# A change to a kernel

A Trainium2 kernel in Tile. Each change is traced through the code before it is run; then its result is given, and at the end why.

## The inputs

From the reference program:

~~~python
kernel_name = 'mk_decoder_preln_d2_seqx_r8_54b733'
~~~

The reference program's inputs, by name, type and shape:

~~~text
x: float32 [64, 64, 128]
ctx_1024: float32 [64, 64, 128]
mask_1x1xSxS2_bk0: bool [1, 1, 64, 64]
L0_attn_w_dw: float32 [128, 3]
L0_attn_w_pw: float32 [128, 128]
L0_attn_w_qkv: float32 [384, 128]
L0_attn_w_o: float32 [128, 128]
L0_attn_w_gate: float32 [128, 128]
L0_attn_b_gate: float32 [128]
L0_attn_ln_g: float32 [128]
L0_attn_ln_b: float32 [128]
L0_attn_w_moe_gate: float32 [4, 128]
L0_attn_w1: float32 [4, 512, 128]
L0_attn_b1: float32 [4, 512]
L0_attn_w2: float32 [4, 128, 512]
L0_attn_b2: float32 [4, 128]
L0_xattn_g1: float32 [128]
L0_xattn_b1: float32 [128]
L0_xattn_g2: float32 [128]
L0_xattn_b2: float32 [128]
L0_xattn_Wq: float32 [128, 1024]
L0_xattn_Wkv: float32 [128, 2048]
L0_xattn_Wout: float32 [1024, 128]
L0_ffn_router_w: float32 [8, 128]
L0_ffn_rg: float32 [8, 128, 512]
L0_ffn_ru: float32 [8, 128, 512]
L0_ffn_rd: float32 [8, 512, 128]
L0_ffn_sg: float32 [128, 1024]
L0_ffn_su: float32 [128, 1024]
L0_ffn_sd: float32 [1024, 128]
L1_attn_Wq: float32 [128, 128]
L1_attn_bq: float32 [128]
L1_attn_Wk: float32 [128, 128]
L1_attn_bk: float32 [128]
L1_attn_Wv: float32 [128, 128]
L1_attn_bv: float32 [128]
L1_attn_Wo: float32 [128, 128]
L1_attn_bo: float32 [128]
L1_xattn_Wq: float32 [128, 1024]
L1_xattn_Wk: float32 [128, 1024]
L1_xattn_Wv: float32 [128, 1024]
L1_xattn_Wo: float32 [1024, 128]
L1_xattn_rel_bias: float32 [16, 32]
L1_ffn_router_w: float32 [8, 128]
L1_ffn_router_b: float32 [8]
L1_ffn_expert_w: float32 [8, 128, 128]
L1_ffn_expert_b: float32 [8, 128]
~~~

## The kernel

This version passes the check below. Parts that the changes do not touch are left out, as marked.

~~~python
from contextlib import ExitStack
import concourse.bass as bass
import concourse.tile as tile
from concourse import mybir
from concourse._compat import with_exitstack
F32 = mybir.dt.float32
I32 = mybir.dt.int32
U8 = mybir.dt.uint8
AF = mybir.ActivationFunctionType
ALU = mybir.AluOpType
AX = mybir.AxisListType.X
PSUM = bass.MemoryType.PSUM
DRAM = bass.MemoryType.DRAM
P = 128
D = 128
# ... lines 16 to 22 left out
NEG = -1.0e38
E0 = 4
E1 = 8
CAP = max(int(1.25 * NTOK / E1), 1)
NSLOT = E1 * CAP
C_ID, C_BT, C_ST, C_ONE = 0, 128, 256, 384
C_COS, C_SIN, C_CAUS, C_HM, C_BM = 512, 520, 528, 592, 608
C_REV, C_SLOT, C_TRASH, C_MHALF = 610, 618, 626, 658
C_N = 662
A_DW, A_LNG, A_LNB, A_MG, A_B1 = 0, 3, 4, 5, 9
A_PW, A_QK, A_V, A_O, A_G = 25, 153, 665, 793, 921
A_N = 1049
R_BG, R_B2 = 0, 128
R_N = 640
R1_BV, R1_BO, R1_RB, R1_EB = 0, 128, 256, 264
R1_N = 1288
L_BQ, L_BK, L_RW, L_Q, L_K, L_V, L_O = 0, 1, 2, 10, 138, 266, 394
L_N = 522
@with_exitstack
def decoder(ctx: ExitStack, tc: tile.TileContext, io: dict, out: bass.AP):
    nc = tc.nc
    fixed = [False]
    def in_order(ins):
        return tc.keep_in_program_order(ins) if fixed[0] else ins
    def mm(*args, **kwargs):
        return in_order(nc.tensor.matmul(*args, **kwargs))
    def transpose(*args):
        return in_order(nc.tensor.transpose(*args))
    def behind_all(engine):
        last = next(i for i in reversed(nc.cur_bb.bb.instructions) if i.engine == engine)
        return tc.issue_after(last)
    class Kept:
        def __init__(self, engine):
            self.engine = engine
        def __getattr__(self, name):
            return lambda *args, **kwargs: in_order(getattr(self.engine, name)(*args, **kwargs))
    class Engines:
        def pin(self):
            self.vector, self.scalar, self.gpsimd = Kept(nc.vector), Kept(nc.scalar), Kept(nc.gpsimd)
        def unpin(self):
            self.vector, self.scalar, self.gpsimd = nc.vector, nc.scalar, nc.gpsimd
    eng = Engines()
    eng.unpin()
    class Group:
        pass
    todo = {}
    def at(slot, place, f, *args):
        todo.setdefault((slot, place), []).append((f, args))
    def run_todo():
        fixed[0] = True
        for key in sorted(todo):
            for f, args in todo[key]:
                f(*args)
        fixed[0] = False
        todo.clear()
    const = ctx.enter_context(tc.tile_pool(name="const", bufs=1))
    resid = ctx.enter_context(tc.tile_pool(name="resid", bufs=1))
    dram = ctx.enter_context(tc.tile_pool(name="dram", bufs=1, space=DRAM))
    cst = const.tile([P, C_N], F32, tag="cst", name="cst")
    nc.sync.dma_start(out=cst, in_=io["cst"])
    ident = cst[:, C_ID : C_ID + P]
    ones = cst[:, C_ONE : C_ONE + P]
    ones_row = cst[0:1, C_ONE : C_ONE + P]
    x_in = io["x"].rearrange("(g i b) s d -> g (b s) i d", g=NG, i=TG)
    c_in = io["ctx"].rearrange("(g i b) s d -> g (b s) i d", g=NG, i=TG)
    o_out = out.rearrange("(g i b) s d -> g (b s) i d", g=NG, i=TG)
    xres = [resid.tile([P, TG, D], F32, tag=f"x{g}", name=f"x{g}") for g in range(NG)]
    sidx = resid.tile([P, NG * TG, 2], I32, tag="sidx", name="sidx")
    gidx = resid.tile([P, NG * TG, 2], I32, tag="gidx", name="gidx")
    wtop = resid.tile([P, NG * TG, 2], F32, tag="wtop", name="wtop")
    xg_dram = dram.tile([NSLOT, D], F32, tag="xg", name="xg_dram")
    y_dram = dram.tile([NSLOT + 1, D], F32, tag="yd", name="y_dram")
    banks = {}
    def psum_pool(stack, name, turns=False, **bufs):
        assert sum(bufs.values()) == 8
        banks.clear()
        banks.update(bufs, turns=turns, pool=stack.enter_context(tc.tile_pool(name=name, bufs=2, space=PSUM)))
    def psum(tag, shape, name):
        if not banks["turns"]:
            return banks["pool"].tile(shape, F32, tag=tag, name=name, bufs=banks[tag])
# ... lines 103 to 108 stand in the diff
        mv = pool.tile([P, TG, 2], F32, tag="mv", name=f"mv_{nm}", bufs=4)[:, 0:n]
        for i in range(n):
            eng.vector.bn_stats(out=st[:, i, :], in_=src[:, i, :])
            eng.vector.bn_aggr(out=mv[:, i, :], in_=st[:, i, :])
        return mv
    def inv_sqrt(pool, v, eps, nm):
        n = v.shape[1]
        ve = pool.tile([P, TG], F32, tag="ve", name=f"ve_{nm}")[:, 0:n]
        eng.vector.tensor_scalar(ve, v, eps, None, ALU.add)
        r = pool.tile([P, TG], F32, tag="rs", name=f"rs_{nm}", bufs=6)[:, 0:n]
        eng.gpsimd.tensor_tensor(out=r, in0=ve, in1=cst[:, C_MHALF : C_MHALF + n], op=ALU.pow)
        return r
    def var_after(pool, v, r, nm):
        v2 = pool.tile([P, TG], F32, tag="v2", name=f"v2_{nm}")
        eng.vector.tensor_tensor(out=v2, in0=r, in1=r, op=ALU.mult)
        eng.vector.tensor_tensor(out=v2, in0=v2, in1=v, op=ALU.mult)
        return v2
    def normalise(dst, src, mv, r):
        for i in range(src.shape[1]):
            eng.vector.tensor_scalar(
                dst[:, i, :], src[:, i, :], mv[:, i, 0:1], r[:, i : i + 1], ALU.subtract, ALU.mult
            )
    def transpose4(src, nm):
        n = min(src.shape[1], TG)
        pt = psum(next(t for t in ("tp", "bank", "mm") if t in banks), [P, TG, P], f"pt_{nm}")[:, 0:n]
        for i in range(n):
            transpose(pt[:, i, :], src[:, i, :], ident)
        return pt
    def bcast(ap, n):
        return ap.unsqueeze(2).to_broadcast([ap.shape[0], ap.shape[1], n])
    def mid(ap, n):
        return ap.unsqueeze(1).to_broadcast([ap.shape[0], n, ap.shape[1]])
    def split_b(pt):
        return pt.rearrange("p i t -> p (i t)").rearrange("p (b t) -> p b t", b=8)
    def glu(dst, w_g, w_u, c, rhs, n, pool, nm):
        pg = psum("sc", [P, n], f"gg_{nm}")
        mm(pg, lhsT=w_g[:, c * P : (c + 1) * P], rhs=rhs, start=True, stop=True)
        pu = psum("mm", [P, n], f"gu_{nm}")
        mm(pu, lhsT=w_u[:, c * P : (c + 1) * P], rhs=rhs, start=True, stop=True)
        th = pool.tile([P, n], F32, tag="th", name=f"gth_{nm}")
        nc.scalar.activation(th, pg, AF.Tanh, scale=0.5)
        nc.vector.scalar_tensor_tensor(th, th, 1.0, pg, ALU.add, ALU.mult)
        nc.vector.tensor_tensor(out=dst, in0=th, in1=pu, op=ALU.mult)
    def first_max(pool, e, mx, n, nm):
        t = e.shape[1]
        eq = pool.tile([P, TG, n], F32, tag="fm_eq", name=f"eq_{nm}")[:, 0:t]
        eng.vector.tensor_tensor(out=eq, in0=e, in1=bcast(mx, n), op=ALU.is_equal)
        eng.vector.tensor_tensor(out=eq, in0=eq, in1=mid(cst[:, C_REV : C_REV + n], t), op=ALU.mult)
        m2 = pool.tile([P, TG], F32, tag="fm_m2", name=f"m2_{nm}")[:, 0:t]
        eng.vector.tensor_reduce(out=m2, in_=eq, axis=AX, op=ALU.max)
        oh = pool.tile([P, TG, n], F32, tag="fm_oh", name=f"oh_{nm}", bufs=4)[:, 0:t]
        eng.vector.tensor_tensor(out=oh, in0=eq, in1=bcast(m2, n), op=ALU.is_equal)
        return oh
    def exp_shifted(pool, lg, n, nm):
        t = lg.shape[1]
        mx = pool.tile([P, TG], F32, tag="es_mx", name=f"mx_{nm}")[:, 0:t]
        eng.vector.tensor_reduce(out=mx, in_=lg, axis=AX, op=ALU.max)
        e = pool.tile([P, TG, n], F32, tag="es_e", name=f"e_{nm}")[:, 0:t]
        eng.vector.tensor_tensor(out=e, in0=lg, in1=bcast(mx, n), op=ALU.subtract)
        eng.scalar.activation(e, e, AF.Exp)
        return e
    wp1 = ctx.enter_context(tc.tile_pool(name="w1", bufs=1))
    layer0 = ctx.enter_context(ExitStack())
    wp0 = layer0.enter_context(tc.tile_pool(name="w0", bufs=1))
    pa = ExitStack()
    wpa = pa.enter_context(tc.tile_pool(name="w0a", bufs=1))
    def load(pool, shape, nm, src, dtype=F32):
        t = pool.tile(shape, dtype, tag=nm, name=nm, bufs=1)
        nc.sync.dma_start(out=t, in_=src)
        return t
    wqk = wp0.tile([P, 16, D], F32, tag="wqk", name="wqk")
    wvo = wp0.tile([P, 16, D], F32, tag="wvo", name="wvo")
    nc.sync.dma_start(out=xres[0], in_=x_in[0])
    wa = load(wpa, [P, A_N], "wa", io["wa"])
    onehot = load(wp1, [32, 2 * S - 1], "onehot", io["onehot"])
    relb = load(wp1, [32, 16], "relb", io["relb"])
    bg = load(wpa, [P, 1], "bg", io["rows"][0, R_BG : R_BG + D].rearrange("(p o) -> p o", o=1))
    b2 = load(wpa, [E0, D], "b2", io["rows"][0, R_B2 : R_B2 + E0 * D].rearrange("(e d) -> e d", d=D))
    mk8 = wp1.tile([P, S], U8, tag="mk8", name="mk8")
    for u in range(2):
# ... lines 189 to 191 left out
    with pa:
# ... lines 193 to 234 left out
        V.tensor_reduce(
            out=hm4, in_=cst[:, C_HM : C_HM + 16].rearrange("p (r c) -> p c r", c=4), axis=AX, op=ALU.add
        )
        bt = cst[:, C_BT : C_BT + P]
# ... lines 239 to 241 left out
        for k, col in enumerate((C_COS, C_SIN)):
            tab = once([P, 16, 8], f"tab{k}")
            V.tensor_copy(tab, mid(cst[:, col : col + 8], 16))
            pt = psum("mm", [P, P], f"rot{k}")
            nc.tensor.transpose(pt, tab.rearrange("p h d -> p (h d)"), ident)
# ... lines 247 to 398 left out
        def out_rows(s):
            x4 = xres[s.g]
            x2 = psum("mm", [P, TG, P], f"x2_{s.g}")
            for i in range(TG):
                transpose(x2[:, i, :], s.x2T[:, i, :], ident)
# ... lines 404 to 428 left out
        def moe_shares(s):
            pw = psum("mm", [E0, TG, P], f"gwT_{s.g}")
            for i in range(TG):
                transpose(pw[:, i, :], s.gw[:, i, :], ident)
            s.gwT = sm.tile([E0, TG, P], F32, tag="gwT", name=f"gwT_{s.g}")
            A.copy(s.gwT, pw)
# ... lines 435 to 504 left out
        def fold(nm, c4):
            dst, left, right = folds[nm]
            pw = [psum("mm", [P, 4, D], f"w{nm}_{c4}_{hh}") for hh in range(2)]
            for c in range(4):
                for hh in range(2):
                    hs = slice(S * hh, S * hh + S)
                    mm(
                        pw[hh][:, c, :],
# ... lines 513 to 517 left out
            for hh in range(2):
                d4 = dst[:, 8 * c4 : 8 * c4 + 8, :].rearrange("p (c e) d -> p e c d", e=2)[:, hh]
                if hh:
                    V.tensor_copy(d4, pw[hh])
                else:
                    A.copy(d4, pw[hh])
# ... lines 524 to 763 left out
    with ExitStack() as pa:
# ... lines 765 to 899 left out
            s.before = sm.tile([P, TG, E1], F32, tag="before", name=f"before_{g}")
# ... lines 901 to 908 left out
        def ffn_places(s):
# ... lines 910 to 912 left out
            mm(pp, lhsT=cst[:, C_ST : C_ST + P], rhs=s.msk, start=True, stop=False)
# ... lines 914 to 917 left out
            nc.vector.tensor_tensor(
                out=sl, in0=pp, in1=mid(cst[:, C_SLOT : C_SLOT + E1], TG), op=ALU.add
            )
            tr = cst[:, C_TRASH + TG * g : C_TRASH + TG * g + TG]
# ... lines 922 to 1001 left out
    with ExitStack() as pb:
# ... lines 1003 to 1007 left out
        for ex in range(E1):
# ... lines 1009 to 1021 left out
            nc.tensor.transpose(pt, xe[:, 4, :], ident)
# ... lines 1023 to 1045 left out
    with ExitStack() as pc:
        psum_pool(pc, "psC", turns=True, bank=8)
# ... lines 1048 to 1063 left out
        caus = mid(cst[:, C_CAUS : C_CAUS + S], 4)
# ... lines 1065 to 1149 left out
        def attn_queries(s):
            pq = psum("bank", [P, 512], f"aq_{s.g}")
# ... lines 1152 to 1154 left out
        def attn_keys(s):
            s.pk = psum("bank", [P, 512], f"ak_{s.g}")
# ... lines 1157 to 1165 left out
        def attn_v(s):
            pv = psum("bank", [P, 8, 8, 8], f"av_{s.g}")
# ... lines 1168 to 1182 left out
        def attn_scores(s, i):
            psc = [psum("bank", [P, 4, S], f"asc_{s.g}_{i}_{r}") for r in range(4)]
# ... lines 1185 to 1207 left out
        def attn_sums(s, i):
            py = psum("bank", [P, 8, 2, 9], f"apy_{s.g}_{i}")
# ... lines 1210 to 1230 left out
        def attn_out(s):
            po = psum("bank", [P, TG, D], f"apo_{s.g}")
# ... lines 1233 to 1243 left out
        def project(s, nm, k):
# ... lines 1245 to 1250 left out
            for c in (4 * c4, 4 * c4 + 2):
                pq = psum("bank", [P, 2, 256], f"x{nm}_{s.g}_{hf}_{c}")
# ... lines 1253 to 1261 left out
        def cross_v(s, i, j):
            if i not in s.v:
                s.v[i] = big.tile([P, 16, S], F32, tag="v", name=f"v_{s.g}_{i}", bufs=5)
            pq = psum("bank", [P, 8, S], f"xv_{s.g}_{i}_{j}")
# ... lines 1266 to 1273 left out
        def cross_scores(s, i):
            qT, kT = s.proj["qT", i // 2], s.proj["kT", i // 2]
            psc = [psum("bank", [P, 4, P], f"xsc_{s.g}_{i}_{hh}") for hh in range(2)]
# ... lines 1277 to 1302 left out
        def cross_sums(s, i):
            pa = [psum("bank", [P, 2, 2, 2, S], f"xav_{s.g}_{i}_{b}") for b in range(2)]
# ... lines 1305 to 1320 left out
        def cross_out(s, i):
            x4 = xres[s.g]
            pz = psum("bank", [P, D], f"xz_{s.g}_{i}")
# ... lines 1324 to 1336 left out
        def ffn_logits(f):
            g, hT, n = f"{f.g}{f.i}", f.hT["e"], f.n
            pl = psum("bank", [P, TG, E1], f"el_{g}")[:, 0:n]
# ... lines 1340 to 1354 left out
        def ffn_shares(f):
            po = psum("bank", [E1, TG, P], f"oht_{f.g}_{f.i}")[:, 0 : f.n]
            for i in range(f.n):
                transpose(po[:, i, :], f.oh[:, i, :], ident)
            f.ohT = sm.tile([E1, TG, P], F32, tag="ohT", name=f"ohT_{f.g}_{f.i}")[:, 0 : f.n]
            A.copy(f.ohT, po)
        def ffn_bias(f):
            pb = psum("bank", [P, TG, D], f"eb_{f.g}_{f.i}")[:, 0 : f.n]
# ... lines 1363 to 1366 left out
        def ffn_experts(f, i, j):
            f.pe = psum("bank", [P, 4, D], f"ey_{f.g}_{f.i}_{i}_{j}")
# ... lines 1369 to 1440 left out
            (-2.05, 2, 7, attn_sums, 3),
            (-1.69, 2, 7, attn_out_features),
            (-1.48, 1, 6, cross_v, 0, 1),
            (-1.36, 2, 7, attn_out),
            (-1.3, 1, 6, cross_v, 1, 0),
            (-1.27, 2, 7, project, "kT", 1),
            (-1.21, 2, 7, cross_norm),
            (-1.15, 2, 7, norm_shift, "x"),
            (-0.82, 2, 7, norm_rows, "x"),
            (-0.76, 2, 7, by_feature, "x"),
            (-0.58, 2, 7, project, "qT", 0),
            (0.03, 1, 6, project, "qT", 1),
            (0.18, 1, 6, cross_scores, 0),
            (0.36, 1, 6, cross_exp, 0),
            (0.48, 1, 6, cross_whole, 0),
            (0.63, 1, 6, cross_scores, 1),
            (0.69, 1, 6, project, "qT", 2),
            (0.78, 1, 6, cross_keys, 0, 0),
            (1.02, 1, 6, project, "qT", 3),
            (1.35, 1, 6, cross_keys, 0, 1),
            (1.38, 1, 6, cross_exp, 1),
            (1.44, 1, 6, cross_whole, 1),
            (1.65, 1, 6, cross_scores, 2),
            (2.01, 1, 6, cross_v, 2, 1),
            (2.1, 1, 6, cross_v, 1, 1),
            (2.25, 1, 6, cross_exp, 2),
            (2.28, 1, 6, cross_v, 2, 0),
            (2.37, 1, 6, cross_keys, 1, 1),
            (2.4, 1, 6, cross_whole, 2),
            (2.43, 1, 6, cross_keys, 1, 0),
            (2.46, 1, 6, cross_scores, 3),
            (2.49, 1, 6, cross_sums, 0),
            (2.55, 1, 6, cross_keys, 2, 0),
            (2.58, 1, 6, cross_exp, 3),
            (2.61, 1, 6, cross_whole, 3),
            (2.76, 1, 6, cross_sums, 1),
            (2.82, 1, 6, cross_v, 3, 0),
            (2.91, 1, 6, cross_out, 0),
            (3.06, 1, 6, cross_out, 1),
            (3.27, 1, 6, cross_keys, 2, 1),
            (3.33, 1, 6, cross_v, 3, 1),
            (3.36, 1, 6, cross_sums, 2),
            (3.45, 1, 6, cross_out, 2),
            (4.12, 0, 5, cross_keys, 3, 0),
            (4.15, 0, 5, cross_keys, 3, 1),
            (4.21, 0, 5, cross_sums, 3),
            (4.39, 0, 5, cross_out, 3),
        ):
            for g in range(lo, hi + 1):
                at(0, round(TG * g + when, 4), f, who[g], *args)
        for when, lo, hi, f, *args in (
            (2.94, 1, 6, ffn_sums, 0),
            (3.15, 1, 6, ffn_sums, 1),
            (4.0, 1, 6, ffn_sums, 2),
            (4.42, 0, 5, ffn_sums, 3),
            (4.45, 0, 5, norm_root, "e"),
            (4.6, 0, 5, norm_shift, "e"),
            (4.81, 0, 5, norm_rows, "e"),
            (5.71, 0, 5, by_feature, "e"),
            (5.89, 0, 5, ffn_logits),
            (5.98, 0, 5, ffn_experts, 0, 0),
            (6.04, 0, 5, ffn_experts, 0, 1),
            (6.07, 0, 5, ffn_choice),
            (6.13, 0, 5, ffn_shares),
            (6.19, 0, 5, ffn_add, 0, 0),
            (6.34, 0, 5, ffn_add, 0, 1),
            (6.97, 0, 5, ffn_experts, 1, 0),
            (7.0, 0, 5, ffn_add, 1, 0),
            (7.09, 0, 5, ffn_bias),
            (7.51, 0, 5, ffn_experts, 1, 1),
            (7.54, 0, 5, ffn_add, 1, 1),
            (8.33, 0, 4, ffn_experts, 2, 0),
            (8.57, 0, 4, ffn_add, 2, 0),
            (8.87, 0, 4, ffn_experts, 2, 1),
            (8.96, 0, 4, ffn_add, 2, 1),
            (9.2, 0, 4, ffn_experts, 3, 0),
            (9.32, 0, 4, ffn_add, 3, 0),
            (9.41, 0, 4, ffn_experts, 3, 1),
            (9.59, 0, 4, ffn_add, 3, 1),
        ):
# ... lines 1521 to 1526 stand in the diff
            (1.447, 0, combine, 1),
            (1.448, 0, fetch, 2),
            (1.449, 0, cross_v, 1, 1),
            (1.45, 0, fetch, 0),
            (1.451, 0, combine, 0),
            (1.452, 1, cross_load),
            (1.453, 0, fetch, 3),
            (1.454, 0, project, "kT", 0),
            (1.455, 0, combine, 2),
            (1.456, 0, cross_v, 3, 0),
            (1.457, 1, fetch, 2),
            (1.458, 1, project, "kT", 2),
            (1.459, 0, combine, 3),
            (1.46, 0, cross_v, 3, 1),
            (1.461, 0, norm_root, "a"),
            (1.462, 0, norm_shift, "a"),
            (1.463, 1, project, "kT", 1),
            (1.464, 0, project, "kT", 1),
            (1.465, 1, fetch, 0),
            (1.466, 0, norm_rows, "a"),
            (1.467, 0, by_feature, "a"),
            (1.468, 1, fetch, 3),
            (1.469, 1, fetch, 1),
            (1.47, 1, combine, 0),
            (1.471, 2, fetch, 2),
            (1.472, None, clear, 0),
            (1.473, 0, cross_v, 1, 0),
            (1.474, 1, combine, 3),
            (1.475, 0, attn_keys),
            (1.476, 0, attn_masked, (0,)),
            (1.477, 1, combine, 2),
            (1.478, 1, combine, 1),
            (1.479, 0, attn_masked, (3,)),
            (1.48, 1, norm_root, "a"),
            (1.481, 0, attn_masked, (1,)),
            (1.482, 0, attn_queries),
            (1.483, 0, attn_masked, (2,)),
            (1.484, 1, project, "kT", 0),
            (1.485, 0, attn_scores, 0),
            (1.486, 1, norm_shift, "a"),
            (1.487, 0, cross_v, 0, 1),
            (1.488, 0, attn_v),
            (1.489, 1, norm_rows, "a"),
            (1.49, 0, attn_scores, 2),
            (1.491, 0, attn_scores, 1),
            (1.492, 0, attn_exp, 0),
            (1.493, 1, by_feature, "a"),
            (1.494, 0, attn_keys_first, 0, 0),
            (1.495, 0, attn_keys_first, 0, 1),
            (1.496, 0, attn_exp, 2),
            (1.497, 1, attn_queries),
            (1.498, 0, attn_scores, 3),
            (1.499, 0, attn_keys_first, 2, 0),
            (1.5, 0, attn_sums, 0),
            (1.501, 0, attn_exp, 1),
            (1.502, 2, fetch, 0),
            (1.503, 0, attn_keys_first, 2, 1),
            (1.504, 0, attn_keys_first, 1, 0),
            (1.505, 0, attn_keys_first, 1, 1),
            (1.506, 0, attn_exp, 3),
            (1.507, 0, attn_bias),
            (1.508, 2, fetch, 1),
            (1.509, 0, attn_sums, 2),
            (1.51, 1, attn_keys),
            (1.511, 0, attn_keys_first, 3, 0),
            (1.512, 0, attn_keys_first, 3, 1),
            (1.513, 1, attn_masked, (3,)),
            (1.514, 0, attn_sums, 1),
            (1.515, 0, attn_sums, 3),
            (1.516, 1, attn_masked, (1,)),
            (1.517, 1, attn_masked, (2,)),
            (1.518, 0, attn_out_features),
            (1.519, 1, attn_bias),
            (1.52, None, clear, 1),
            (1.521, 0, cross_v, 2, 0),
            (1.522, 1, attn_masked, (0,)),
            (1.523, 0, attn_out),
            (1.524, 0, cross_norm),
            (1.525, 0, norm_shift, "x"),
            (1.526, 2, fetch, 3),
# ... lines 1607 to 1707 left out
            (4.435, 3, norm_shift, "a"),
            (4.56, 2, attn_sums, 1),
            (4.58, 3, norm_rows, "a"),
            (25.005, 7, project, "kT", 3),
            (25.53, 7, cross_v, 1, 1),
            (26.955, 6, cross_keys, 3, 1),
            (26.985, 6, cross_keys, 3, 0),
            (27.21, 7, cross_v, 1, 0),
            (27.426, 7, project, "qT", 1),
            (27.432, 6, cross_sums, 3),
            (27.438, 7, cross_scores, 0),
            (27.444, 7, cross_exp, 0),
            (27.465, 7, cross_scores, 1),
            (27.48, 6, cross_out, 3),
            (27.495, (5, 0), ffn_experts, 3, 0),
            (27.52, 7, cross_whole, 0),
            (27.53, (5, 0), ffn_add, 3, 0),
            (27.6167, (5, 0), ffn_experts, 2, 0),
            (27.6933, 7, cross_v, 0, 0),
            (27.77, 7, project, "qT", 2),
            (27.8467, (5, 0), ffn_add, 2, 0),
            (27.9233, (6, 0), ffn_sums, 3),
            (28.001, (6, 0), norm_root, "e"),
            (28.002, 7, cross_exp, 1),
            (28.003, (6, 0), norm_shift, "e"),
            (28.004, 7, cross_v, 0, 1),
            (28.005, 7, project, "qT", 3),
            (28.006, 7, cross_keys, 0, 1),
            (28.007, 7, cross_whole, 1),
            (28.008, 7, cross_keys, 0, 0),
            (28.009, 7, cross_scores, 2),
            (28.01, (6, 0), norm_rows, "e"),
            (28.011, 7, cross_scores, 3),
            (28.012, 7, cross_keys, 1, 0),
            (28.013, (6, 0), by_feature, "e"),
            (28.014, 7, cross_keys, 1, 1),
            (28.015, 7, cross_sums, 0),
            (28.016, 7, cross_exp, 2),
            (28.017, (6, 0), ffn_logits),
            (28.018, 7, cross_sums, 1),
            (28.019, 7, cross_whole, 2),
            (28.02, (6, 0), ffn_choice),
            (28.021, 7, cross_out, 0),
            (28.022, (5, 0), ffn_experts, 2, 1),
            (28.023, (7, 0), ffn_sums, 0),
            (28.024, (5, 0), ffn_add, 2, 1),
            (28.025, (7, 0), norm_root, "e"),
            (28.026, 7, cross_out, 1),
            (28.027, 7, cross_keys, 2, 0),
            (28.028, 7, cross_exp, 3),
            (28.029, (6, 0), ffn_experts, 1, 0),
            (28.03, 7, cross_v, 2, 0),
            (28.031, (7, 1), ffn_sums, 0),
            (28.032, (7, 1), norm_root, "e"),
            (28.033, 7, cross_keys, 2, 1),
            (28.034, (6, 0), ffn_add, 1, 0),
            (28.035, 7, cross_v, 2, 1),
            (28.036, 7, cross_whole, 3),
            (28.037, (7, 0), norm_shift, "e"),
            (28.038, (6, 0), ffn_experts, 1, 1),
            (28.039, (7, 0), norm_rows, "e"),
            (28.04, (7, 1), norm_shift, "e"),
            (28.041, (5, 0), ffn_experts, 3, 1),
            (28.042, (7, 0), by_feature, "e"),
            (28.043, (6, 0), ffn_add, 1, 1),
            (28.044, (6, 0), ffn_experts, 0, 0),
            (28.045, (5, 0), ffn_add, 3, 1),
            (28.046, (7, 1), norm_rows, "e"),
            (28.047, (7, 0), ffn_logits),
            (28.048, 7, cross_sums, 2),
            (28.049, 7, cross_v, 3, 0),
            (28.05, (7, 0), ffn_choice),
            (28.051, (7, 1), by_feature, "e"),
            (28.052, (6, 0), ffn_experts, 2, 0),
            (28.053, (6, 0), ffn_add, 0, 0),
            (28.054, (6, 0), ffn_add, 2, 0),
            (28.055, 7, cross_out, 2),
            (28.056, (7, 2), ffn_sums, 0),
            (28.057, (7, 2), norm_root, "e"),
            (28.058, (7, 0), ffn_shares),
# ... lines 1788 to 1793 stand in the diff
            (28.065, 7, cross_keys, 3, 0),
            (28.066, (6, 0), ffn_shares),
            (28.067, (7, 0), ffn_experts, 0, 0),
# ... lines 1797 to 1802 stand in the diff
            (28.074, (7, 2), norm_rows, "e"),
            (28.075, (7, 2), by_feature, "e"),
            (28.076, (6, 0), ffn_bias),
# ... lines 1806 to 1811 stand in the diff
            (28.083, 7, cross_out, 3),
            (28.084, (7, 2), ffn_shares),
            (28.085, (7, 3), ffn_sums, 0),
# ... lines 1815 to 1820 stand in the diff
            (28.092, (7, 1), ffn_experts, 0, 0),
            (28.093, (7, 3), by_feature, "e"),
            (28.094, (6, 0), ffn_add, 3, 1),
# ... lines 1824 to 1829 stand in the diff
            (28.101, (7, 3), ffn_choice),
            (28.102, (7, 1), ffn_experts, 0, 1),
            (28.103, (7, 3), ffn_shares),
# ... lines 1833 to 1838 stand in the diff
            (28.11, (7, 3), ffn_add, 0, 1),
        ):
            at(0, when, f, *([] if w is None else [who[w]]), *args)
        run_todo()
        eng.unpin()
def _constants():
    import numpy as np
    f = np.float32
    p = np.arange(P)
    c = np.zeros((P, C_N), f)
    c[:, C_ID : C_ID + P] = np.eye(P)
    same = (p[:, None] // S) == (p[None, :] // S)
    c[:, C_BT : C_BT + P] = (p[:, None] <= p[None, :]) & same
    c[:, C_ST : C_ST + P] = p[:, None] < p[None, :]
    c[:, C_ONE : C_ONE + P] = 1.0
    inv = f(1.0) / f(10000.0) ** (np.arange(0, 8, 2, dtype=f) / f(8))
    th = (p % S).astype(f)[:, None] * inv[None, :]
    c[:, C_COS : C_COS + 8] = np.repeat(np.cos(th), 2, axis=1)
    c[:, C_SIN : C_SIN + 8 : 2] = -np.sin(th)
    c[:, C_SIN + 1 : C_SIN + 8 : 2] = np.sin(th)
    c[:, C_CAUS : C_CAUS + S] = np.where(np.arange(S)[None, :] <= (p % S)[:, None], 0.0, NEG)
    c[:, C_HM : C_HM + 16] = (p[:, None] // 8) == np.arange(16)[None, :]
    c[:, C_BM : C_BM + 2] = (p[:, None] // S) == np.arange(2)[None, :]
    c[:, C_REV : C_REV + 8] = 8 - np.arange(8)
    c[:, C_SLOT : C_SLOT + 8] = CAP * np.arange(8)
    c[:, C_TRASH : C_TRASH + 32] = NSLOT + P * np.arange(32)[None, :] + p[:, None]
    c[:, C_MHALF : C_MHALF + 4] = -0.5
    d = np.maximum(np.arange(127) - 63, 0)
    safe = np.maximum(d, 1).astype(f)
    large = 16 + (np.log(safe / f(16)) / np.log(f(8)) * f(16)).astype(np.int32)
    bucket = np.where(d < 16, d, np.minimum(large, 31))
    oh = (np.arange(32)[:, None] == bucket[None, :]).astype(f)
    return c, oh
def kernel(**inputs):
    import numpy as np
    import concourse.bacc as bacc
    from concourse.bass_utils import run_bass_kernel_spmd as run
    def a(name):
        return np.asarray(inputs[name])
    def c(v):
        return np.ascontiguousarray(v)
    cst, onehot = _constants()
    swap = np.arange(P) ^ 1
    qkv = a("L0_attn_w_qkv")
    q, k, v = qkv[0:P], qkv[P : 2 * P], qkv[2 * P :]
    wa = np.concatenate(
        [
            a("L0_attn_w_dw"),
            a("L0_attn_ln_g")[:, None],
            a("L0_attn_ln_b")[:, None],
            a("L0_attn_w_moe_gate").T,
            a("L0_attn_b1").reshape(16, P).T,
            a("L0_attn_w_pw").T,
            q.T,
            k.T,
            q[swap].T,
            k[swap].T,
            v.T,
            a("L0_attn_w_o").T,
            a("L0_attn_w_gate").T,
        ],
        axis=1,
    )
    rows = np.concatenate(
        [
            a("L0_attn_b_gate"),
            a("L0_attn_b2").reshape(-1),
        ]
    )[None, :]
    rows1 = np.concatenate(
        [a("L1_attn_bv"), a("L1_attn_bo"), a("L1_ffn_router_b"), a("L1_ffn_expert_b").reshape(-1)]
    )[None, :]
    wl = np.concatenate(
        [a("L1_attn_bq")[:, None], a("L1_attn_bk")[:, None], a("L1_ffn_router_w").T]
        + [a(f"L1_attn_{n}") for n in ("Wq", "Wk", "Wv", "Wo")],
        axis=1,
    )
    wo = a("L1_xattn_Wo").reshape(2, 2, 2, 2, S, D).transpose(2, 4, 0, 3, 1, 5).reshape(P, 8, D)
    relb = a("L1_xattn_rel_bias").reshape(2, 4, 2, 32).transpose(3, 0, 2, 1).reshape(32, 16)
    arrays = {
        "cst": cst,
# ... lines 1920 to 1959 left out
~~~

## The check

Each version is built for the chip and then run in the instruction-level simulator with its race detector on. The run must end, and the outputs must be finite and agree with the reference within bounds. A version can fail by a data race, a semaphore race, a deadlock, NaN or inf, wrong values, a read of memory that it has not written, or a refusal by the build. The simulator fills memory that was never written with NaN and refuses most reads of bytes that still belong to an earlier tile. Tile gives a tile its slot at its first write; tiles of one tag take their slots in the order in which the code first writes them, while other ready work may be reordered; a deadlock over slots is found when the kernel is built. The race detector takes semaphore waits and drains, with what follows from them, as order. Queue order serves between TensorE's matmuls and transposes, except in the row-tile case below; on another engine it does not order a compute instruction's write after an earlier compute instruction's read, whatever the distance. It also counts as data races, when nothing orders them, two engines on one PSUM bank and 32-partition quadrant, reads included; two matmuls from different row tiles of one tiling mode into one bank and quadrant; and two Pool instructions in which different Q7 cores both read or both write the same 16 partitions, the cores being counted from each operand's start partition. A wait on an engine's compute instruction covers its earlier compute instructions. Most reads of SBUF or PSUM bytes last written under another tensor's name are refused, padding included.

## Change 1, to the kernel above

~~~diff
--- before.py
+++ after.py
@@ -103,6 +103,10 @@
         turn = banks.get((tag, "next"), 0)
         banks[tag, "next"] = turn + 1
         return banks["pool"].tile(shape, F32, tag=f"{tag}{turn % banks[tag]}", name=name, bufs=1)
+    def warm(n):
+        pw = psum("bank", [P, 512], "warm")
+        for _ in range(n):
+            mm(pw, lhsT=ident, rhs=cst[:, 0:512], start=True, stop=True)
     def ln_stats(pool, src, nm):
         n = src.shape[1]
         st = pool.tile([P, TG, 6], F32, tag="st", name=f"st_{nm}")
@@ -1521,6 +1525,20 @@
             for g in range(lo, hi + 1):
                 at(0, round(TG * g + when, 4), f, who[g, 0], *args)
         for when, w, f, *args in (
+            (-100.14, None, warm, 2),
+            (-100.13, None, warm, 2),
+            (-100.12, None, warm, 2),
+            (-100.11, None, warm, 2),
+            (-100.1, None, warm, 2),
+            (-100.09, None, warm, 2),
+            (-100.08, None, warm, 2),
+            (-100.07, None, warm, 2),
+            (-100.06, None, warm, 2),
+            (-100.05, None, warm, 2),
+            (-100.04, None, warm, 2),
+            (-100.03, None, warm, 2),
+            (-100.02, None, warm, 2),
+            (-100.01, None, warm, 2),
             (1.444, 0, fetch, 1),
             (1.445, 0, cross_load),
             (1.446, 0, project, "kT", 3),
@@ -1788,6 +1806,7 @@
             (28.059, (6, 0), ffn_experts, 0, 1),
             (28.06, (7, 1), ffn_logits),
             (28.061, (6, 0), ffn_add, 0, 1),
+            (28.0615, None, warm, 2),
             (28.062, 7, cross_v, 3, 1),
             (28.063, (7, 0), ffn_bias),
             (28.064, 7, cross_keys, 3, 1),
@@ -1797,6 +1816,7 @@
             (28.068, (7, 2), norm_shift, "e"),
             (28.069, (7, 1), ffn_choice),
             (28.07, (7, 0), ffn_experts, 0, 1),
+            (28.0705, None, warm, 2),
             (28.071, (7, 0), ffn_add, 0, 0),
             (28.072, (6, 0), ffn_experts, 2, 1),
             (28.073, (7, 0), ffn_add, 0, 1),
@@ -1806,6 +1826,7 @@
             (28.077, (7, 2), ffn_logits),
             (28.078, (6, 0), ffn_add, 2, 1),
             (28.079, 7, cross_sums, 3),
+            (28.0795, None, warm, 2),
             (28.08, (7, 1), ffn_shares),
             (28.081, (6, 0), ffn_experts, 3, 0),
             (28.082, (7, 2), ffn_choice),
@@ -1815,6 +1836,7 @@
             (28.086, (7, 3), norm_root, "e"),
             (28.087, (6, 0), ffn_add, 3, 0),
             (28.088, (6, 0), ffn_experts, 3, 1),
+            (28.0885, None, warm, 2),
             (28.089, (7, 1), ffn_bias),
             (28.09, (7, 3), norm_shift, "e"),
             (28.091, (7, 3), norm_rows, "e"),
@@ -1824,6 +1846,7 @@
             (28.095, (7, 1), ffn_add, 0, 0),
             (28.096, (7, 3), ffn_logits),
             (28.097, (7, 2), ffn_bias),
+            (28.0975, None, warm, 2),
             (28.098, (7, 3), ffn_experts, 0, 1),
             (28.099, (7, 2), ffn_experts, 0, 0),
             (28.1, (7, 3), ffn_experts, 0, 0),
@@ -1833,6 +1856,7 @@
             (28.104, (7, 2), ffn_add, 0, 0),
             (28.105, (7, 2), ffn_experts, 0, 1),
             (28.106, (7, 1), ffn_add, 0, 1),
+            (28.1065, None, warm, 2),
             (28.107, (7, 3), ffn_bias),
             (28.108, (7, 2), ffn_add, 0, 1),
             (28.109, (7, 3), ffn_add, 0, 0),
~~~

### Trace

1. The diff, hunk by hunk.
- `warm(n)`: takes a PSUM tile of `[P, 512]` fp32 (2 KiB per partition, one bank) through `psum("bank", ...)` and issues `n` matmuls into it with `lhsT=ident` and `rhs=cst[:, 0:512]`, both flags true.
- The list before `1.444`: fourteen `warm, 2` entries at places -100.14 to -100.01, that is 14 tiles and 28 matmuls.
- Six single entries, at 28.0615, 28.0705, 28.0795, 28.0885, 28.0975 and 28.1065: one tile and two matmuls each.
- Tags touched are `bank0` to `bank7`, one slot each. No SBUF tile is added, and no semaphore is written by hand.

2. Does the dispatch call `warm` correctly? An entry such as `(-100.14, None, warm, 2)` unpacks to `w=None`, `f=warm`, `args=[2]`. The line `at(0, when, f, *([] if w is None else [who[w]]), *args)` stores `(warm, (2,))`, so `run_todo` calls `warm(2)`. `clear` uses the same form at 1.472. Places are floats in tuples and sort without comparing functions. The name `pw` is local.

3. Are the operands legal and written? `ident` is `cst[:, 0:128]`, so K=128 and M=128. The moving operand is 512 fp32 columns, within the 128×512 limit, and the output is 512 fp32, one bank exactly, which the Trainium skill's PSUM page gives as the limit of one matmul. `cst` has 662 columns, and one DMA, `nc.sync.dma_start(out=cst, in_=io["cst"])`, fills all of them at the start. Columns 0 to 511 hold the identity, two 0/1 masks and ones. The -1.0e38 values begin at `C_CAUS` = 528, outside the slice. The products are finite.

4. Which slots do the first warms take? `psum_pool(pc, "psC", turns=True, bank=8)` resets `banks`, and the counter goes up by one per tile. If the left-out setup has taken t tiles, the warms take turns t to t+13. With t=0, they take tags 0 to 7, then 0 to 5; the first real tile after them gets tag 6. Every later tile shifts by 14 turns (6 modulo 8). A uniform shift leaves each tile's predecessor the tile eight turns earlier, so among the old tiles the waits stay as they were until the tail. Banks left by the earlier pool belong to tiles whose accessors Tile tracks, and the first tiles of `psC` had to wait for those banks before the change as well.

5. Can a warm wait for its own slot for ever? Warm number 9 (tag 0) needs warm number 1 released. That tile's only accessors are its two matmuls, which are earlier in PE order. No reader on another engine is needed, so the release follows. The same holds for warms 10 to 14 and for the first eight real tiles after them.

6. In the tail, does an inserted turn make a tile wait for one whose reader comes later in the pinned order? That needs a tile that lives over eight later turns.
- `ffn_experts` stores `f.pe`. The printed order has `(6, 0) ffn_experts, 0, 0` at 28.044, then `2, 0` at 28.052, and only then `ffn_add, 0, 0` at 28.053. A later read of `f.pe` by `ffn_add` would find the second tile, so the passing order suggests that the bank is emptied within `ffn_experts`; its body is left out.
- Taking the worse case, that it is held until `ffn_add`: `(7, 3) ffn_experts, 0, 1` at 28.098 to its add at 28.11 sees (7,2) `0, 0`, (7,3) `0, 0`, (7,1) `0, 1`, `ffn_shares`, (7,2) `0, 1`, warm and `ffn_bias`: seven turns. Seven is below eight.
- (7,0) `0, 0` at 28.067 to 28.071 sees one expert tile and one warm. (6,0) `3, 1` at 28.088 to 28.094 sees warm, bias, (7,1) experts and one transpose tile.
- `cross_scores, 3` stands at 28.011 and `cross_exp, 3` at 28.028, before the first tail warm, so no insertion lies between them.
- `s.pk` belongs to attention; for group 7 `attn_out` is at 28 - 1.36 = 26.64, before the tail warms.
No printed lifetime reaches eight turns.

7. Can a warm overwrite a bank still being read? Its first matmul takes the slot only after the earlier tile's release, which depends on all its accessors, ScalarE and VectorE reads included. That also covers bank conflicts between a reader and PE. The second matmul of a warm follows the first in TensorE's queue.

8. What orders the next tile's matmul behind a warm, now that no reader stands between? Both are TensorE, and the Trainium skill states that matmuls start and complete in program order. The exception is different row tiles of one tiling mode. Warm uses K=128, all rows. The warm at 28.0615 is followed by `cross_v`, `ffn_bias`, two experts, a warm, an expert, a transpose tile, and eighth by `(6, 0) ffn_bias`, if the left-out functions take no other turn. If that contracts over the 8 expert rows of `ohT`, it is a small row tile in another tiling mode, not a different row tile of the same mode. Full-height and short products thus do not form the forbidden pair.

9. Do accumulate bits or stale data leak? Each warm sets the bits over a whole bank, the state ordinary matmuls also leave. A later group whose first matmul has `start=True` clears them for its quadrants. The bodies of several groups are left out, but the banks already rotated through arbitrary earlier contents. Nothing reads a warm tile, and readers of later tiles read bytes those tiles write.

10. Is the repeated name `"warm"` a conflict? Tiles made in a loop with the default naming repeat names too, and slots go by tag. No read under that name exists. The Trainium skill does not say more.

11. Weighing. No hunk changes an operand that reaches an output. The riskiest new access is the matmul that reuses a warm's bank with no reader between; TensorE program order closes it, together with the tile release in `bufs=1` slots. The second risk, a slot cycle in the tail, is bounded at seven turns. The forecast is that the version passes; what remains open is the unseen bodies.

Verdict before the run: it passes the check (chance of passing: 89 in 100).

### Result

The version passed the check.

## Why change 1 passed

A near version deadlocked:

~~~text
DeadlockException: Deadlock detected!
Tile warm_20602 (needed by I-20603, InstMatmult from kernel.py::48) is waiting for a slot of tag 'bank3' of pool 'psC' (bufs=1); all of that tag's slots are held by ey_7_3_0_1_20559.
If the tiles on a line above must be live at the same time, raise bufs= for their tag or give some of them another tag.
  line 1980, in kernel: with tile.TileContext(nc) as tc:
~~~

From that version to this one (the hunks that bear on the fault; 6 others are left out):

~~~diff
--- before.py
+++ after.py
@@ -1852,10 +1857,5 @@
             (28.105, (7, 2), ffn_experts, 0, 1),
             (28.106, (7, 1), ffn_add, 0, 1),
-            (28.1064, None, warm, 2),
             (28.1065, None, warm, 2),
-            (28.1066, None, warm, 2),
-            (28.1067, None, warm, 2),
-            (28.1068, None, warm, 2),
-            (28.1069, None, warm, 2),
             (28.107, (7, 3), ffn_bias),
             (28.108, (7, 2), ffn_add, 0, 1),
~~~

The place closest to breaking is the tail. `ffn_experts` for `(7, 3)`, `0, 1` takes a bank at 28.098, and its `ffn_add` comes at 28.11. Under `tag=f"{tag}{turn % banks[tag]}"` with `bufs=1`, the eighth later tile needs that same bank. The printed tiles in between are the experts of 28.099, 28.1 and 28.102, the shares of 28.103 and the experts of 28.105: five.

Between 28.098 and 28.11 the passing version adds only `(28.1065, None, warm, 2)`, the sixth. `ffn_bias` at 28.107 is the seventh, and only adds follow.

The near version had six warms from 28.1064 to 28.1069. The third, 28.1066, is then the eighth tile. That fits the message: `warm_20602` waits for `bank3`, held by `ey_7_3_0_1_20559`. The pinned order puts that warm before `ffn_bias`, and the reader of the held tile, taken to be that `ffn_add`, after it. The likely cycle is that the add waits behind bias work on its engine, which waits on TensorE behind the warm. Those bodies are left out.

The deciding rule comes from the code's rotation and pinned order, and the message fits it: fewer than eight later tiles may be taken before a tile's last read, where that read waits behind work that needs TensorE behind the eighth. A build deadlock gives no program.

On a chip. No chip run of this version is shown, and a pass in the simulator leaves that open.

The trace in hindsight. The forecast was right. Step 6 decided it, by counting "seven turns" for `(7, 3) ffn_experts, 0, 1`; the recount gives seven. Its aside that "the bank is emptied within `ffn_experts`" is contradicted by the message, which shows `ey_7_3_0_1_20559` still holding `bank3` at a later warm, where a read pinned ahead of that warm would have let it go; the step's worse case fits the message. Step 8 is false where it says "eighth by `(6, 0) ffn_bias`": it omits `(6, 0) ffn_shares` at 28.066, so the bias comes later than eighth. Steps 6 and 8 both rested on left-out bodies. The pass settles, for the simulator, the doubts about slot cycles, row tiles and the repeated name.

To carry over. When filler tiles are added to a PSUM rotation of one-slot tags in pinned program order, count the tiles taken between each tile's write and its last read. In this kernel's `psC`, the eighth later tile must not come before that read, where the read waits behind work that needs TensorE behind that tile.
